# A change to a kernel

A Trainium2 kernel in raw Bass. Each change is traced through the code before it is run; then its result is given, and at the end why.

## The inputs

From the reference program:

~~~python
kernel_name = 'mk_decoder_postln_d1_seqx_r4_7d43ac'
~~~

The reference program's inputs, by name, type and shape:

~~~text
x: float32 [32, 256, 256]
ctx_1024: float32 [32, 256, 256]
mask_BxSxS2_bf0: bool [32, 256, 256]
L0_attn_lmlg: float32 [256]
L0_attn_theta: float32 [256]
L0_attn_last_conv_init: float32 [256]
L0_xattn_Wq: float32 [256, 256]
L0_xattn_bq: float32 [256]
L0_xattn_Wk: float32 [256, 256]
L0_xattn_bk: float32 [256]
L0_xattn_Wv: float32 [256, 256]
L0_xattn_bv: float32 [256]
L0_xattn_ln_g: float32 [256]
L0_xattn_ln_b: float32 [256]
L0_ffn_scale: float32 [256]
L0_ffn_centroids: float32 [8, 256]
L0_ffn_up_w: float32 [8, 256, 1024]
L0_ffn_down_w: float32 [8, 512, 256]
~~~

## The kernel

This version passes the check below. Parts that the changes do not touch are left out, as marked.

~~~python
import numpy as np
import concourse.bass as bass
from concourse import mybir
from contextlib import ExitStack
F32 = mybir.dt.float32
F32R = mybir.dt.float32r
BF16 = mybir.dt.bfloat16
U32 = mybir.dt.uint32
I32 = mybir.dt.int32
ALU = mybir.AluOpType
ACT = mybir.ActivationFunctionType
AX = mybir.AxisListType
P = 128
SEQ, TOK, C = 32, 256, 256
NCH = C // P
NTC = TOK // P
H = 16
DH = C // H
HPC = H // NCH
E, HID = 8, 512
HCH = HID // P
UPW, DNW = NCH * 2 * HID, HCH * C
LN_EPS, RMS_EPS = 1e-5, 1e-6
ROWW = C + 2
CAP = SEQ * TOK + P
PAD = E * CAP
NTILES = SEQ * TOK // P + E - 1
SETUP_DVE = 23
CENT_SQ = 20
PICK = 6
SLOT = 6
PARAMS = 13
UP_STEPS = (-2, -1, 0, 1, 2, 3, SEQ - 1, SEQ)
UNROLL = 8
NOID = 1 << 20
STACK = 3 * DH
AUG = STACK + 1
TWO_PI_A = 6.28125
TWO_PI_B = float(np.float32(2 * np.pi - TWO_PI_A))
TWO_PI_C = float(np.float32(2 * np.pi - TWO_PI_A - TWO_PI_B))
ROUND = 1.5 * 2 ** 23
class Item:
    def __init__(self, i, k):
        self.i, self.k = i, k
        self.runtime = not isinstance(i, int)
    def __add__(self, d):
        return Item(self.i, self.k + d)
    def __sub__(self, d):
        return Item(self.i, self.k - d)
    def mod(self, m):
        return self.k % m
    def times(self, c, j=0):
        return self.i * (UNROLL * c) + (self.k * c + j) if self.runtime else self.k * c + j
    def uses(self, m):
        return self.i * (UNROLL // m) + (self.k // m + 1) if self.runtime else self.k // m + 1
    def edge(self):
        return not 5 <= self.k < SEQ - 3
    def within(self, lo, hi):
        return self.runtime or lo <= self.k < hi
def build(nc, x, ctx_in, lmlg, theta, last_conv, Wq, bq, Wk, bk, Wv, bv, ln_g, ln_b, ffn_scale, centroids, up_w, down_w, out):
    stack = ExitStack()
    with stack:
        def sb(name, shape, dt=F32):
            return stack.enter_context(nc.sbuf_tensor(name, shape, dt))
        def bank(name, scope=stack):
            return scope.enter_context(nc.psum_tensor(name, [P, 512], F32))
        def sem(name):
            return stack.enter_context(nc.semaphore(name))
        q_dram = nc.dram_tensor("q_pieces", (2, NCH, 2, P, TOK), F32)
        k_dram = nc.dram_tensor("k_pieces", (2, NCH, 2, P, TOK), F32)
        m_dram = nc.dram_tensor("neg_max", (2, 2, HPC, TOK), F32)
        buckets = nc.dram_tensor("buckets", (PAD + P, ROWW), F32)
# ... lines 73 to 83 left out
        def sb1(name, shape, dt=F32):
            return phase1.enter_context(nc.sbuf_tensor(name, shape, dt))
        with phase1:
# ... lines 87 to 122 left out
            VW = DH + 1
# ... lines 124 to 173 left out
            def wait(eng, name, item, per=1, j=None):
                if not item.runtime and item.k >= SEQ:
                    item, j = Item(0, SEQ - 1), per
                wait_value(eng, name, item.times(per, per if j is None else j))
            def wait_value(eng, name, v):
                sm = s[name] if isinstance(name, str) else name
                if isinstance(v, int):
                    if v > 0:
                        eng.wait_ge(sm, v)
                else:
                    eng.wait_ge(sm, v)
                    after_register_wait(eng)
            def wait_ring(eng, sm, item, ring, per):
                if not item.runtime:
                    while item.k >= SEQ:
                        item = item - ring
                wait_value(eng, sm, item.uses(ring) * per)
            def after_register_wait(eng):
                if eng.engine in (mybir.EngineType.Pool, mybir.EngineType.SP):
                    eng.sem_inc(s["pool_waits" if eng.engine == mybir.EngineType.Pool else "sp_waits"], 1)
            def steps(eng, body):
                for n in range(-2, SEQ + 3):
                    body(Item(0, n))
            def active(item):
                return item.within(0, SEQ)
# ... lines 199 to 201 left out
            def bcast(v):
                return v.rearrange("(a n) -> a n", a=1).to_broadcast([P, C])
            @block.sync
            def _(sp):
                def load_x(item):
                    if not active(item):
                        return
                    p = item.mod(2)
                    wait(sp, "u_ok", item - 2)
                    sp.dma_start(xt[:, p], x_v[:, bass.ds(item.times(NTC), NTC), :]).then_inc(x_in[p], 16)
                def load_context(item):
                    if not active(item):
                        return
                    p = item.mod(2)
                    wait(sp, "ctT_pe", item - 2)
                    sp.dma_start(ct[:, p], c_v[:, bass.ds(item.times(NTC), NTC), :]).then_inc(ctx_in_s[p], 16)
                def write_neg(item, half):
                    if not active(item):
                        return
                    p = item.mod(2)
                    wait(sp, "neg_ok", item, 2, half + 1)
                    wait(sp, neg_in[half], item - 2, 16)
                    sp.dma_start(m_dram[p, half], nm_row[:, :].bitcast(F32)).then_inc(s["neg_out"], 16)
                def read_neg(item, half):
                    if not active(item):
                        return
                    p = item.mod(2)
                    wait(sp, "neg_out", item, 32, 16 * half + 16)
                    sp.dma_start(q_st[64 * p + STACK:64 * p + AUG, half * HPC:(half + 1) * HPC, :].bitcast(F32),
                                 m_dram[p, half:half + 1]).then_inc(neg_in[half], 16)
                def write_piece(item, dram, w, piece, out):
                    if active(item):
                        sp.dma_start(dram[item.mod(2), :, w].rearrange("o p t -> p o t"), piece[:, :, :].bitcast(F32))\
                            .then_inc(out[item.mod(2)], 16)
                def read_stack(item, half, st, dram, out, once, twice):
                    if not active(item):
                        return
                    p = item.mod(2)
                    b = 64 * p
                    wait_ring(sp, out[p], item, 2, 32)
                    wait(sp, "t_pe", item - 2, H, HPC * (half + 1))
                    hs = slice(half * HPC, (half + 1) * HPC)
                    pieces = dram[p, half].rearrange("w (c h) t -> (w c) h t", h=HPC)
                    sp.dma_start(st[b + once:b + once + DH, hs, :].bitcast(F32), pieces[0:DH]).then_inc(stack_in[half], 16)
                    sp.dma_start(st[b + twice:b + twice + 2 * DH, hs, :].bitcast(F32), pieces).then_inc(stack_in[half], 16)
                def read_q(item, half):
                    read_stack(item, half, q_st, q_dram, q_out, 0, DH)
                def read_k(item, half):
                    read_stack(item, half, k_st, k_dram, k_out, 2 * DH, 0)
# ... lines 251 to 258 left out
                for dst, src in ((bq_sb, bq), (bk_sb, bk), (scale_col, ffn_scale)):
                    sp.dma_start(dst[:, :], src.rearrange("(o p) -> p o", p=P), allow_slow_non_contiguous=True).then_inc(s["params"], 16)
                for dst, src in ((g_bc[:, :], ln_g), (b_bc[:, :], ln_b), (scale_bc[:, :], ffn_scale)):
                    sp.dma_start(dst, bcast(src)).then_inc(s["params"], 16)
                sp.dma_start(bv_bc, bcast(bv)).then_inc(s["params"], 16)
                sp.dma_start(cent, centroids).then_inc(s["params"], 16)
                def ups(e):
                    dst = up_sb[:, e * UPW:(e + 1) * UPW].bitcast(F32).rearrange("p (o n) -> p o n", o=NCH)
                    sp.dma_start(dst, up_w[e].rearrange("(o p) n -> p o n", p=P)).then_inc(s["ups"], 16)
                def step(t):
                    nxt = t + 1
                    load_x(t + 3)
                    load_context(t + 3)
                    write_neg(t - 1, 1)
                    read_neg(t - 1, 1)
                    if active(nxt):
                        for half in range(2):
                            wait(sp, stack_in[half], nxt - 2, 64)
                        wait(sp, "q_ok", nxt, 4, 2)
                    write_piece(nxt, q_dram, 0, q_hi, q_out)
                    if active(nxt):
                        wait(sp, "q_cut", nxt)
                    write_piece(nxt, q_dram, 1, q_lo, q_out)
                    read_q(nxt, 0)
                    if active(nxt):
                        wait(sp, "k_ok", nxt, 4, 2)
                    write_piece(nxt, k_dram, 0, k_hi, k_out)
                    if active(nxt):
                        wait(sp, "k_cut", nxt)
                    write_piece(nxt, k_dram, 1, k_lo, k_out)
                    write_neg(t, 0)
                    read_k(nxt, 0)
                    read_neg(t, 0)
                    read_q(nxt, 1)
                    read_k(nxt, 1)
                    if t.k in UP_STEPS:
                        ups(UP_STEPS.index(t.k))
# ... lines 296 to 298 left out
                for p in range(2):
                    sp.wait_ge(scat[p], 16 * NTC * SEQ // 2)
            @block.gpsimd
            def _(pool):
# ... lines 303 to 310 left out
                g.memset(before[:, :], 1.0).then_inc(s["setup_pool"], 1)
                g.memset(k_st[:, :, :].bitcast(F32), 1.0).then_inc(s["setup_pool"], 1)
                g.memset(v_aug[:, :, :, :], 1.0).then_inc(s["setup_pool"], 1)
                g.memset(state[:, 1], 0.0).then_inc(s["setup_pool"], 1)
                g.memset(pad_row[:, :], 0.0).then_inc(s["setup_pool"], 1)
                g.iota(ids[:, :, :], pattern=[[TOK, SEQ], [P, NTC]], base=0, channel_multiplier=1).then_inc(s["setup_pool"], 1)
                g.iota(expert_no[:, :, :], pattern=[[0, NTC], [1, E]], base=0, channel_multiplier=0,
                       allow_small_or_imprecise_dtypes=True).then_inc(s["setup_pool"], 1)
                g.iota(filled[:, :], pattern=[[CAP, E]], base=0, channel_multiplier=0,
                       allow_small_or_imprecise_dtypes=True).then_inc(s["setup_pool"], 1)
                g.memset(bv_cut[:, :], 0.0).then_inc(s["setup_pool"], 1)
                pool.wait_ge(s["setup_pool"], 12)
# ... lines 323 to 332 left out
                def conv_products(item):
                    if not active(item):
                        return
                    wait(pool, "conv", item - 1, 5)
                    g.tensor_tensor(by_re[:, :, :, :], state[:, 0].unsqueeze(1).to_broadcast(both), pair_b, ALU.mult).then_inc(s["conv"], 1)
                def conv_real(item):
                    if not active(item):
                        return
                    wait(pool, "conv", item, 5, 1)
                    wait(pool, "u_ok", item - 1)
                    g.tensor_tensor(state[:, 0], by_re[:, 1], state[:, 1], ALU.subtract).then_inc(s["conv"], 1)
                def conv_imag(item, j):
                    if not active(item):
                        return
                    if j == 0:
                        wait(pool, "conv", item, 5, 2)
                        g.tensor_tensor(state[:, 1], state[:, 1], re_b, ALU.mult).then_inc(s["conv"], 1)
                    else:
                        wait(pool, "conv", item, 5, 3)
                        g.tensor_tensor(state[:, 1], state[:, 1], by_re[:, 0], ALU.add).then_inc(s["conv"], 1)
                def conv_input(item):
                    if not active(item):
                        return
                    wait_ring(pool, x_in[item.mod(2)], item, 2, 16)
                    wait(pool, "conv", item, 5, 4)
                    g.tensor_tensor(state[:, 0], state[:, 0], xt[:, item.mod(2)], ALU.add).then_inc(s["conv"], 1)
                def rstd(item, ready, per, mv, rs, done):
                    if not active(item):
                        return
                    wait(pool, ready, item, per)
                    g.tensor_scalar(rs[:, 0], mv[:, :, 1], LN_EPS, None, ALU.add).then_inc(s[done], 1)
                    wait(pool, done, item, 2, 1)
                    g.tensor_tensor(rs[:, 1], rs[:, 0], neg_half[:, :].to_broadcast([P, NTC]), ALU.pow).then_inc(s[done], 1)
                def rms(item):
                    if not active(item):
                        return
                    p = item.mod(2)
                    wait(pool, "rstd2", item, 2)
                    wait_ring(pool, scat[p], item - 2, 2, 16 * NTC)
                    g.tensor_tensor(ms2[:, 0], mv2[:, :, 1], rs2[:, 1], ALU.mult).then_inc(s["rms"], 1)
                    wait(pool, "rms", item, 4, 1)
                    g.tensor_tensor(ms2[:, 1], ms2[:, 0], rs2[:, 1], ALU.mult).then_inc(s["rms"], 1)
                    wait(pool, "rms", item, 4, 2)
                    g.tensor_scalar(ms2[:, 2], ms2[:, 1], RMS_EPS, None, ALU.add).then_inc(s["rms"], 1)
                    wait(pool, "rms", item, 4, 3)
                    g.tensor_tensor(row[:, p, :, C], ms2[:, 2], neg_half[:, :].to_broadcast([P, NTC]), ALU.pow).then_inc(s["rms"], 1)
                def weigh(item):
                    if not active(item):
                        return
                    wait(pool, "x2_ok", item, 2)
                    wait(pool, "nx_ok", item - 1, 2)
                    g.tensor_tensor(xw[:, :, :], row[:, item.mod(2), :, 0:C], scale_bc[:, :].unsqueeze(1).to_broadcast([P, NTC, C]),
                                    ALU.mult).then_inc(s["xw_ok"], 1)
                def offset(item):
                    if not active(item):
                        return
                    wait(pool, "nx_ok", item, 2)
                    wait(pool, "pick", item - 1, PICK, 2)
                    g.tensor_tensor(dist[:, 0], cent_norm[:, :].unsqueeze(1).to_broadcast([P, NTC, E]),
                                    nx[:, :].unsqueeze(2).to_broadcast([P, NTC, E]), ALU.add).then_inc(s["offset"], 1)
                def cut(item, src, hi, lo, ready, done, out):
                    if not active(item):
                        return
                    wait(pool, ready, item, 4)
                    wait_ring(pool, out[(item - 1).mod(2)], item - 1, 2, 32)
                    g.tensor_tensor(lo[:, :, :], src, hi[:, :, :].bitcast(F32), ALU.subtract).then_inc(s[done], 1)
                def step(t):
                    n, a, b = t + 1, t - 2, t - 3
                    first = t.k < 0
                    if first:
                        rstd(t + 2, "ln1", 4, mv1, rs1, "rstd1")
                    conv_products(t + 3)
                    weigh(b)
                    if active(a):
                        wait(pool, "x1_ok", a, 2)
                        wait(pool, "x1T_pe", a)
                        g.tensor_tensor(x1[:, a.mod(4)], x1[:, a.mod(4)], b_bc[:, :].unsqueeze(1).to_broadcast([P, NTC, C]),
                                        ALU.add).then_inc(s["x1b_ok"], 1)
                    cut(n, q32[:, :, :], q_hi, q_lo, "q_ok", "q_cut", q_out)
                    offset(b)
                    conv_real(t + 3)
                    if not first:
                        rstd(t + 2, "ln1", 4, mv1, rs1, "rstd1")
                    conv_imag(t + 3, 0)
                    cut(n, k32[:, :, :], k_hi, k_lo, "k_ok", "k_cut", k_out)
                    conv_imag(t + 3, 1)
                    rstd(a, "lnx", 4, mvx, rsx, "rstdx")
                    if active(b):
                        p = b.mod(2)
                        wait(pool, "slot_ok", b, SLOT)
                        wait(pool, "id_ok", b)
                        wait(pool, "rms", b, 4)
                        for c in range(NTC):
                            g.indirect_dma_start(out=buckets[:, :], out_offset=bass.IndirectOffsetOnAxis(ap=slot[:, p, c:c + 1], axis=0),
                                                 in_=row[:, p, c, :], in_offset=None, bounds_check=PAD - 1,
                                                 oob_is_err=False).then_inc(scat[p], 16)
                    conv_input(t + 3)
                    rstd(a, "ln2", 4, mv2, rs2, "rstd2")
                    rms(a)
                conv_products(Item(0, 0))
                conv_real(Item(0, 0))
                conv_imag(Item(0, 0), 0)
                conv_imag(Item(0, 0), 1)
                conv_input(Item(0, 0))
                steps(pool, step)
            @block.scalar
            def _(act):
                a_ = nc.scalar
                act.wait_ge(s["angles_in"], 2 * 16)
                a_.activation(lm_t, lm_t, ACT.Exp).then_inc(s["setup_act"], 1)
                act.wait_ge(s["setup_act"], 1)
                a_.activation(decay_re, lm_t, ACT.Exp, scale=-1.0).then_inc(s["setup_act"], 1)
                act.wait_ge(s["setup_dve"], 8)
                a_.activation(trig[:, 0], angle, ACT.Sin).then_inc(s["setup_act"], 1)
                a_.activation(trig[:, 1], angle2, ACT.Sin).then_inc(s["setup_act"], 1)
                def neg_round(item, half, b):
                    wait(act, "negT", item, 2, half + 1)
                    wait_value(act, "neg_out", item.times(32, 16 * half))
                    a_.activation(nm_row[:, :], M_ps[b][0:HPC, 0:TOK], ACT.Copy).then_inc(s["neg_ok"], 1)
                def copy_sums(item, pair):
                    wait(act, "pv", item, 4, 2 * pair + 2)
                    if pair == 0:
                        wait(act, "x_pe", item - 1, 2)
                    a_.activation(oT[:, 2 * pair:2 * pair + 2, :].rearrange("p g t -> p (g t)"), O_ps[:, :], ACT.Copy).then_inc(s["o_ev"], 1)
                def step(t):
                    prv, n, a, b = t - 1, t + 1, t - 2, t - 3
                    for h in range(H):
                        if active(prv):
                            wait(act, "t_pe", prv, H, h + 1)
                            if h % 4 == 0:
                                used = prv.times(4, h // 4 - 1) if h >= 8 else (prv - 1).times(4, h // 4 + 3)
                                wait_value(act, "pv", used)
                            a_.activation(probs[:, h % 8].rearrange("p k t -> p (k t)"), T_ps[h % 2][:, :], ACT.Exp,
                                          scale=DH ** -0.5).then_inc(s["exp_ok"], 1)
                        if h == 0:
                            if active(n):
                                wait(act, "x1T_pe", n)
                                wait(act, "q_pe", n - 1, 2)
                                a_.activation(x1T[:, :, :].rearrange("p o t -> p (o t)"), M_ps[0][:, :], ACT.Copy).then_inc(s["x1T_ok"], 1)
                        if h == 14 and active(n):
                            wait(act, "qn_pe", n)
                            wait(act, "oq_ok", n - 4, 2)
                            a_.activation(qn[:, n.mod(4)].rearrange("p c d -> p (c d)"), M_ps[2][:, :], ACT.Copy).then_inc(s["qn_ok"], 1)
                        if h == 15 and active(n + 1):
                            wait(act, "ctT_pe", n + 1)
                            wait(act, "v_pe", n, 2)
                            a_.activation(ctT[:, :, :].rearrange("p o t -> p (o t)"), M_ps[0][:, :], ACT.Copy).then_inc(s["ctT_ok"], 1)
                        if h == 1 and active(prv):
                            neg_round(prv, 1, 2)
                        if h == 9 and active(t):
                            neg_round(t, 0, 0)
                        if h == 2 and active(a):
                            copy_sums(a, 1)
                        if h == 3:
                            if active(n):
                                wait(act, "q_pe", n, 2)
                                wait(act, "qn_pe", n - 1)
                                wait_ring(act, q_out[(n - 1).mod(2)], n - 1, 2, 32)
# ... lines 491 to 502 left out
                        if h == 3 and active(b):
                            wait(act, "xnT_pe", b)
                            wait(act, "dist_pe", b - 1)
                            a_.activation(xnT[:, :, :].rearrange("p o t -> p (o t)"), M_ps[2][:, :], ACT.Copy).then_inc(s["xnT_ok"], 1)
                        if h == 13 and active(n):
                            wait(act, "v_pe", n, 2)
                            wait(act, "pv", n - 4, 4)
                            a_.activation(v_aug[:, n.mod(4), :, 0:H * VW].rearrange("p k (h w) -> p k h w", w=VW)[:, :, :, 0:DH],
                                          M_ps[1][:, :].rearrange("p (k h w) -> p k h w", k=NTC, w=DH), ACT.Relu).then_inc(s["v_ok"], 1)
                        if h == 4 and active(b):
                            wait(act, "xw_ok", b)
# ... lines 514 to 524 left out
            def _(pe):
# ... lines 526 to 537 left out
                def flip(dst, src):
                    for oc in range(NCH):
                        for tc in range(NTC):
                            last = t_.transpose(dst[:, oc * TOK + tc * P:oc * TOK + (tc + 1) * P], src[:, tc, oc * P:(oc + 1) * P], ident[:, :])
                    return last
                def neg_flip(item, half, b):
                    wait(pe, "max_ok", item, H, HPC * (half + 1))
                    for c in range(NTC):
                        last = t_.transpose(M_ps[b][0:HPC, c * P:(c + 1) * P], neg_max[:, item.mod(2), c, half * HPC:(half + 1) * HPC], ident[:, :])
                    last.then_inc(s["negT"], 1)
                def weighted_sum(item, grp):
                    wait(pe, "exp_ok", item, H, 4 * grp + 4)
                    if grp == 0:
                        wait(pe, "v_ok", item)
                    wait_value(pe, "o_ev", item.times(2, grp // 2))
                    for kc in range(NTC):
                        for j in range(4):
                            h = 4 * grp + j
                            last = t_.matmul(O_ps[32 * j:32 * j + 32, (grp % 2) * TOK:(grp % 2 + 1) * TOK],
                                             v_aug[:, item.mod(4), kc, h * VW:h * VW + 32], probs[:, h % 8, kc, :],
                                             start=(kc == 0), stop=(kc == NTC - 1))
                    last.then_inc(s["pv"], 1)
                def project(dst, w, xT, oc):
                    for ic in range(NCH):
                        last = t_.matmul(dst[:, oc * TOK:(oc + 1) * TOK], w[:, ic, oc * P:(oc + 1) * P], xT[:, ic, :],
                                         start=(ic == 0), stop=(ic == NCH - 1))
                    return last
                def step(t):
                    cur, prv, n, a, b = t, t - 1, t + 1, t - 2, t - 3
                    for h in range(H):
                        if active(cur):
                            if h % HPC == 0:
                                wait(pe, stack_in[h // HPC], cur, 64)
                            wait_value(pe, "max_ok", cur.times(H, h - 1))
                            base = 64 * cur.mod(2)
                            for c in range(NTC):
                                last = t_.matmul(S_ps[h % 2][:, c * TOK:(c + 1) * TOK], q_st[base:base + STACK, h, c * P:(c + 1) * P],
                                                 k_st[base:base + STACK, h, :], start=True, stop=True)
                            last.then_inc(s["s_pe"], 1)
                        if active(prv):
                            if h % HPC == 0:
                                wait(pe, neg_in[h // HPC], prv, 16)
                            wait_value(pe, "exp_ok", prv.times(H, h - 1))
                            base = 64 * prv.mod(2)
                            for c in range(NTC):
                                last = t_.matmul(T_ps[h % 2][:, c * TOK:(c + 1) * TOK], k_st[base:base + AUG, h, c * P:(c + 1) * P],
                                                 q_st[base:base + AUG, h, :], start=True, stop=True)
                            last.then_inc(s["t_pe"], 1)
                        if h == 0 and active(n):
                            wait(pe, "x1_ok", n, 2)
                            wait(pe, "ctT_ok", n)
                            flip(M_ps[0], x1[:, n.mod(4)]).then_inc(s["x1T_pe"], 1)
                        if h == 1:
                            if active(prv):
                                wait(pe, "qn_ok", t)
                                neg_flip(prv, 1, 2)
                            if active(a):
                                weighted_sum(a, 3)
                        if h in (2, 3) and active(n):
                            wait(pe, "x1T_ok", n)
                            project(M_ps[0], wq_sb, x1T, h - 2).then_inc(s["q_pe"], 1)
                        if h == 3 and active(b):
                            wait(pe, "x2_ok", b, 2)
                            wait(pe, "neg_ok", prv, 2)
                            if t.edge():
                                wait(pe, "slot_ok", b - 1, SLOT)
                            flip(M_ps[2], row[:, b.mod(2)]).then_inc(s["xnT_pe"], 1)
                        if h in (4, 5) and active(a):
                            c = h - 4
                            wait(pe, "o_ev", a, 2)
                            if c == 0:
                                wait(pe, "v_ok", t)
# ... lines 610 to 612 left out
                            else:
                                wait(pe, "q_ok", n, 4)
                                if t.edge():
                                    wait(pe, "ctT_ok", n)
                                    wait(pe, "neg_ok", prv, 2, 1)
                            for g4 in range(H // 4):
                                last = t_.transpose(M_ps[1 - c][:, g4 * P:(g4 + 1) * P], oT[:, g4, c * P:(c + 1) * P], ident[:, :])
# ... lines 620 to 664 left out
                        if h == 14 and active(n):
                            wait(pe, "slot_ok", b, SLOT, 3)
                            wait(pe, "q_ok", n, 4)
                            if t.edge():
                                wait(pe, "neg_ok", prv, 2)
                                wait(pe, "qn_ok", t)
                            for c in range(NTC):
# ... lines 672 to 677 left out
                        if h == 15 and active(n + 1):
                            nn = n + 1
                            wait_ring(pe, ctx_in_s[nn.mod(2)], nn, 2, 16)
                            wait(pe, "neg_ok", cur, 2, 1)
                            if t.edge():
                                wait(pe, "q_ok", n, 4)
# ... lines 684 to 687 left out
            def _(dve):
                v = nc.vector
                done = [0]
                def setup(ins):
                    done[0] += 1
                    ins.then_inc(s["setup_dve"], 1)
                    dve.wait_ge(s["setup_dve"], done[0])
# ... lines 695 to 709 left out
                for k in range(3):
                    at = slice(32 * k, 32 * k + 1)
                    setup(v.tensor_copy(bv_cut[at, :].rearrange("p (c d) -> p c d", c=NTC), bv_bc[at, :].unsqueeze(1).to_broadcast([1, NTC, C])))
                    if k < 2:
                        setup(v.tensor_copy(bv_bf, bv_bc))
                        setup(v.tensor_tensor(bv_bc, bv_bc, bv_bf, ALU.subtract))
                dve.wait_ge(s["setup_pe"], 1)
                ctv = centT[:, :, :].rearrange("p o e -> p (o e)")
                setup(v.tensor_scalar(ctv, M_ps[0][:, 0:NCH * E], -2.0, None, ALU.mult))
                setup(v.scalar_tensor_tensor(cent_sq[:, :, :].rearrange("p o e -> p (o e)"), ctv, 0.25, ctv, ALU.mult, ALU.mult))
                assert done[0] == CENT_SQ
                for o_ in range(NCH):
                    setup(v.tensor_scalar(centT[:, o_], centT[:, o_], scale_col[:, o_:o_ + 1], None, ALU.mult))
                dve.wait_ge(s["setup_pe"], 2)
                setup(v.tensor_copy(cent_norm[:, :], M_ps[1][:, 0:E]))
                assert done[0] == SETUP_DVE
                def stats(item, src, st, name):
                    for c in range(NTC):
                        v.bn_stats(st[:, c], src[:, c]).then_inc(s[name], 1)
                def moments(item, st, mv, name):
                    wait(dve, name, item, 4, 2)
                    dve.sem_inc(s["dve_waits"], 1)
                    for c in range(NTC):
                        v.bn_aggr(mv[:, c], st[:, c]).then_inc(s[name], 1)
                def step(t):
                    cur, prv, nn, a, b = t, t - 1, t + 2, t - 2, t - 3
                    for h in range(H):
                        if active(cur):
                            wait(dve, "s_pe", cur, H, h + 1)
                            if h == 0:
                                wait(dve, "negT", cur - 2, 2)
                            v.tensor_reduce(neg_max[:, cur.mod(2), :, h], S_ps[h % 2][:, :].rearrange("p (c t) -> p c t", c=NTC),
                                            AX.X, ALU.max, negate=True).then_inc(s["max_ok"], 1)
                        if h == 0 and active(b):
                            wait(dve, "rstd2", b, 2)
                            wait_ring(dve, scat[b.mod(2)], b - 2, 2, 16 * NTC)
                            for c in range(NTC):
                                v.tensor_scalar(row[:, b.mod(2), c, 0:C], y2[:, c], mv2[:, c, 0:1], rs2[:, 1, c:c + 1],
                                                ALU.subtract, ALU.mult).then_inc(s["x2_ok"], 1)
                            v.tensor_copy(row[:, b.mod(2), :, C + 1].bitcast(I32), ids[:, b.k]).then_inc(s["id_ok"], 1)
                        if h == 3 and active(nn):
                            wait(dve, "x1_ok", nn - 1, 2)
                            wait(dve, "conv", nn, 5)
                            wait_ring(dve, x_in[nn.mod(2)], nn, 2, 16)
                            v.scalar_tensor_tensor(u[:, :, :], state[:, 0], 1.0, xt[:, nn.mod(2)], ALU.add, ALU.mult).then_inc(s["u_ok"], 1)
                        if h == 4 and active(nn):
                            wait(dve, "u_ok", nn)
                            wait(dve, "rstd1", nn - 1, 2)
                            stats(nn, u, st1, "ln1")
                        if h == 5:
                            if active(a):
                                divide(a, 0, 0)
                            if active(nn):
                                moments(nn, st1, mv1, "ln1")
                            if active(a):
                                divide(a, 0, 1)
                        if h == 6 and active(b):
                            pick(b, 0)
                        if h == 7:
                            if active(a):
                                divide(a, 1, 0)
                            if active(b):
                                pick(b, 1)
                            if active(a):
# ... lines 774 to 812 left out
                        if h == 13 and active(nn):
                            wait(dve, "rstd1", nn, 2)
                            wait(dve, "y_ok", nn - 4, 4)
                            for c in range(NTC):
                                v.tensor_scalar(x1[:, nn.mod(4), c], u[:, c], mv1[:, c, 0:1], rs1[:, 1, c:c + 1],
                                                ALU.subtract, ALU.mult).then_inc(s["x1_ok"], 1)
                        if h == 13 and active(a):
                            wait(dve, "y_ok", a, 4)
# ... lines 821 to 823 left out
                def divide(a, c, stage):
                    src = M_ps[1 - c][:, :].rearrange("p (h w) -> p h w", w=32)
                    if stage == 0:
                        wait(dve, "x_pe", a, 2, c + 1)
                        v.reciprocal(rden[:, c], src[:, :, DH]).then_inc(s["o_ok"], 1)
                    else:
                        wait(dve, "o_ok", a, 4, 2 * c + 1)
                        v.tensor_tensor(o[:, c].rearrange("p (h w) -> p h w", w=DH), src[:, :, 0:DH],
                                        rden[:, c].unsqueeze(2).to_broadcast([P, H, DH]), ALU.mult).then_inc(s["o_ok"], 1)
                def add_queries(a, c):
                    if c == 0:
                        wait(dve, "qn_ok", a)
                    wait(dve, "o_ok", a, 4, 2 * c + 2)
                    v.tensor_tensor(oq[:, c].rearrange("p (o h w) -> p o h w", o=NCH, h=HPC),
                                    o[:, c].rearrange("p (o h w) -> p o h w", o=NCH, h=HPC),
                                    qn[:, a.mod(4), c].rearrange("p (o w h) -> p o h w", o=NCH, h=HPC),
                                    ALU.add).then_inc(s["oq_ok"], 1)
                def gain(a, c):
                    wait(dve, "lnx", a, 4, 3 + c)
                    v.scalar_tensor_tensor(y1[:, c], oq[:, c], mvx[:, c, 0:1], g_bc[:, :],
                                           ALU.subtract, ALU.mult).then_inc(s["y_ok"], 1)
                def pick(b, stage):
                    ch = choice[:, :].unsqueeze(2).to_broadcast([P, NTC, E])
# ... lines 847 to 853 left out
                    if stage == 1:
                        wait(dve, "pick", b, PICK, 2)
                        v.tensor_reduce(least[:, :], dist[:, 1], AX.X, ALU.min).then_inc(s["pick"], 1)
                    if stage == 2:
                        wait(dve, "pick", b, PICK, 3)
# ... lines 859 to 863 left out
                    if stage == 4:
                        wait(dve, "pick", b, PICK, 5)
                        v.tensor_reduce(choice[:, :], cand[:, 1], AX.X, ALU.min).then_inc(s["slot_ok"], 1)
                    if stage == 5:
                        wait(dve, "slot_ok", b, SLOT, 1)
                        v.tensor_tensor(onehot_bf[:, :, :], expert_no[:, :, :], ch, ALU.is_equal).then_inc(s["pick"], 1)
                def slots(b, stage):
# ... lines 871 to 880 left out
                    if stage == 2:
                        wait(dve, "slot_ok", b, SLOT, 4)
                        v.tensor_reduce(slot_f[:, :], place[:, 1], AX.X, ALU.add).then_inc(s["slot_ok"], 1)
                    if stage == 3:
                        wait(dve, "slot_ok", b, SLOT, 5)
                        wait_ring(dve, scat[b.mod(2)], b - 2, 2, 16 * NTC)
                        v.tensor_copy(slot[:, b.mod(2)], slot_f[:, :]).then_inc(s["slot_ok"], 1)
                steps(dve, step)
        def sb2(name, shape, dt=F32):
            return stack.enter_context(nc.sbuf_tensor(name, shape, dt))
        dn_sb = sb2("dn_sb", [P, E * DNW])
        up_hi = sb2("up_hi", [P, E * UPW], F32R)
        base = sb2("base", [1, E])
# ... lines 894 to 901 left out
        RING = 4
# ... lines 903 to 924 left out
        POOL_CUTS = 3
        def const_wait(eng):
            if eng.engine in (mybir.EngineType.Pool, mybir.EngineType.SP):
                eng.sem_inc(z["pool_waits" if eng.engine == mybir.EngineType.Pool else "sp_waits"], 1)
        def wait_value(eng, name, v):
            sm = z[name] if isinstance(name, str) else name
            if isinstance(v, int):
                if v > 0:
                    eng.wait_ge(sm, v)
            else:
                eng.wait_ge(sm, v)
                const_wait(eng)
        def wait(eng, name, item, per=1, j=None):
            wait_value(eng, name, item.times(per, per if j is None else j))
        def wait_ring(eng, sm, item, ring, per):
            wait_value(eng, sm, item.uses(ring) * per)
        def steps(eng, body):
            lead = 4
            loops = (NTILES - 2 - lead) // UNROLL
            for n in range(-2, lead):
                body(Item(0, n))
            with eng.Fori(0, loops) as i:
                for k in range(UNROLL):
                    body(Item(i, lead + k))
            for n in range(lead + UNROLL * loops, NTILES + 2):
                body(Item(0, n))
        def active(item):
            return item.within(0, NTILES)
        with nc.Block() as block:
# ... lines 954 to 964 left out
                def step(t):
                    n = t + 2
                    if active(n):
                        if n.runtime or n.k >= RING:
                            wait(sp, "token_ok", n - RING)
                        r = sp.value_load(tile_row[0:1, bass.ds(n.times(1), 1)], min_val=0, max_val=PAD)
                        sp.dma_start(xr[:, n.mod(RING), :], buckets[bass.ds(r, P), :]).then_inc(tile_in[n.mod(RING)], 16)
# ... lines 972 to 975 left out
            def _(pool):
                g = nc.gpsimd
                kw = dict(allow_small_or_imprecise_dtypes=True, channel_multiplier=0, base=0)
                g.iota(base[:, :], pattern=[[CAP, E]], **kw).then_inc(z["table_pool"], 1)
                g.iota(tno[:, :], pattern=[[1, NTILES]], **kw).then_inc(z["table_pool"], 1)
                for e in range(POOL_CUTS):
# ... lines 982 to 984 left out
                def step(t):
                    m, f = t - 1, t - 2
                    if active(f):
                        wait(pool, "res_ok", f)
                        wait(pool, "token_ok", f)
                        g.indirect_dma_start(out=out_rows, out_offset=bass.IndirectOffsetOnAxis(ap=token[:, f.mod(2):f.mod(2) + 1], axis=0),
                                             in_=res[:, f.mod(2), :], in_offset=None, bounds_check=SEQ * TOK - 1,
                                             oob_is_err=False).then_inc(sent[f.mod(2)], 16)
                    if active(m):
                        wait(pool, "ln3", m, 2)
                        g.tensor_scalar(rs3[:, 0:1], mv3[:, 1:2], LN_EPS, None, ALU.add).then_inc(z["rstd3"], 1)
                        wait(pool, "rstd3", m, 2, 1)
                        g.tensor_tensor(rs3[:, 1:2], rs3[:, 0:1], neg_half[:, :], ALU.pow).then_inc(z["rstd3"], 1)
# ... lines 998 to 1004 left out
                def step(t):
                    m, n = t - 1, t + 1
                    if active(m):
                        wait(act, "gT_pe", m)
                        wait(act, "y_pe", m - 2)
                        a_.activation(gT[:, m.mod(2)], GT_ps[:, :], ACT.Copy).then_inc(z["gT_ok"], 1)
                    if active(t):
                        wait(act, "g_pe", t)
                        wait(act, "gated_ok", m)
                        a_.activation(gate[:, :], G_ps[:, :], ACT.Silu).then_inc(z["gate_ok"], 1)
                    if active(n):
                        wait(act, "xsT_pe", n)
                        wait(act, "a_pe", n - 2)
                        a_.activation(xsT[:, n.mod(2), 0], XT_ps[:, 0:NCH * P], ACT.Copy).then_inc(z["xsT_hi"], 1)
# ... lines 1019 to 1027 left out
                def up(ps, xT, off):
                    terms = [(w, src, c) for c in range(NCH) for w, src in ((0, up_hi), (0, up_sb), (1, up_hi))]
                    for k, (w, src, c) in enumerate(terms):
                        last = t_.matmul(ps[:, :], xT[:, w, c * P:(c + 1) * P], src[:, bass.ds(off + c * 2 * HID, HID)],
                                         start=(k == 0), stop=(k == len(terms) - 1))
                    return last
                def step(t):
                    m, n = t - 1, t + 1
                    if active(m):
                        wait(pe, "gated_ok", m)
                        wait(pe, "gT_ok", m - 1)
                        for c in range(HCH):
                            last = t_.transpose(GT_ps[:, c * P:(c + 1) * P], gated[:, c * P:(c + 1) * P], ident[:, :])
                        last.then_inc(z["gT_pe"], 1)
                    if active(t):
                        off = pe.value_load(tile_up[0:1, bass.ds(t.times(1), 1)], min_val=0, max_val=(E - 1) * UPW)
                        wait(pe, "xsT_lo", t)
                        wait(pe, "gate_ok", m)
                        up(G_ps, xsT[:, t.mod(2)], off + HID).then_inc(z["g_pe"], 1)
                    if active(n):
                        wait(pe, "xs_ok", n)
                        wait(pe, "xsT_lo", t)
                        for c in range(NCH):
                            last = t_.transpose(XT_ps[:, c * P:(c + 1) * P], xs[:, c * P:(c + 1) * P], ident[:, :])
                        last.then_inc(z["xsT_pe"], 1)
                    if active(t):
                        wait(pe, "gated_ok", m)
                        up(A_ps, xsT[:, t.mod(2)], off).then_inc(z["a_pe"], 1)
                    if active(m):
                        off = pe.value_load(tile_dn[0:1, bass.ds(m.times(1), 1)], min_val=0, max_val=(E - 1) * DNW)
                        wait(pe, "gT_ok", m)
                        wait(pe, "y2_ok", m - 1)
                        for c in range(HCH):
                            last = t_.matmul(Y_ps[:, 0:C], gT[:, m.mod(2), c * P:(c + 1) * P], dn_sb[:, bass.ds(off + c * C, C)],
                                             start=(c == 0), stop=(c == HCH - 1))
                        last.then_inc(z["y_pe"], 1)
# ... lines 1064 to 1068 left out
                def setup(ins):
                    done[0] += 1
                    ins.then_inc(z["table"], 1)
                    dve.wait_ge(z["table"], done[0])
# ... lines 1073 to 1097 left out
                def step(t):
                    m, n, f = t - 1, t + 1, t - 2
                    if active(f):
                        wait(dve, "rstd3", f, 2)
                        wait_ring(dve, sent[f.mod(2)], f - 2, 2, 16)
                        v.tensor_scalar(res[:, f.mod(2)], y[:, :], mv3[:, 0:1], rs3[:, 1:2],
                                        ALU.subtract, ALU.mult).then_inc(z["res_ok"], 1)
                    if active(n):
                        wait(dve, "xsT_hi", n)
                        v.tensor_tensor(xsT[:, n.mod(2), 1], XT_ps[:, 0:NCH * P], xsT[:, n.mod(2), 0].bitcast(F32), ALU.subtract).then_inc(z["xsT_lo"], 1)
                    if active(t):
                        wait(dve, "gate_ok", t)
                        wait(dve, "a_pe", t)
                        wait(dve, "gT_pe", m)
                        v.tensor_tensor(gated[:, :], A_ps[:, :], gate[:, :], ALU.mult).then_inc(z["gated_ok"], 1)
                    nn = t + 2
                    if active(nn):
                        wait_ring(dve, tile_in[nn.mod(RING)], nn, RING, 16)
                        wait(dve, "xsT_pe", n)
                        v.scalar_tensor_tensor(xs[:, :], xr[:, nn.mod(RING), 0:C], xr[:, nn.mod(RING), C:C + 1], scale_bc[:, :],
                                               ALU.mult, ALU.mult).then_inc(z["xs_ok"], 1)
                    if active(m):
                        wait(dve, "y_pe", m)
                        wait(dve, "res_ok", f)
                        v.scalar_tensor_tensor(y[:, :], xr[:, m.mod(RING), 0:C], 2.0, Y_ps[:, 0:C],
                                               ALU.mult, ALU.add).then_inc(z["y2_ok"], 1)
                        wait(dve, "y2_ok", m)
                        v.bn_stats(st3[:, :], y[:, :]).then_inc(z["ln3"], 1)
                        wait_ring(dve, sent[m.mod(2)], m - 2, 2, 16)
                        v.tensor_copy(token[:, m.mod(2):m.mod(2) + 1], xr[:, m.mod(RING), C + 1:C + 2].bitcast(U32)).then_inc(z["token_ok"], 1)
                        wait(dve, "ln3", m, 2, 1)
                        dve.sem_inc(z["dve_waits"], 1)
                        v.bn_aggr(mv3[:, :], st3[:, :]).then_inc(z["ln3"], 1)
                steps(dve, step)
TABLE = 23
_INS = ["x", "ctx_1024", "L0_attn_lmlg", "L0_attn_theta", "L0_attn_last_conv_init", "L0_xattn_Wq", "L0_xattn_bq",
        "L0_xattn_Wk", "L0_xattn_bk", "L0_xattn_Wv", "L0_xattn_bv", "L0_xattn_ln_g", "L0_xattn_ln_b",
        "L0_ffn_scale", "L0_ffn_centroids", "L0_ffn_up_w", "L0_ffn_down_w"]
_BY_CHANNEL = {"L0_xattn_Wq", "L0_xattn_bq", "L0_xattn_Wk", "L0_xattn_bk"}
def kernel(**inputs):
# ... lines 1138 to 1141 left out
    for name in _INS:
# ... lines 1143 to 1148 left out
        args.append(nc.dram_tensor(f"in_{name}", a.shape, mybir.dt.from_np(a.dtype), kind="ExternalInput").ap())
    args.append(nc.dram_tensor("out_0", (SEQ, TOK, C), F32, kind="ExternalOutput").ap())
# ... lines 1151 to 1154 left out
~~~

## The check

Each version is built for the chip and then run in the instruction-level simulator with its race detector on. The run must end, and the outputs must be finite and agree with the reference within bounds. A version can fail by a data race, a semaphore race, a deadlock, NaN or inf, wrong values, a read of memory that it has not written, or a refusal by the build. The simulator fills memory that was never written with NaN and refuses most reads of bytes that still belong to an earlier tile.

## Change 1, to the kernel above

~~~diff
--- before.py
+++ after.py
@@ -454,16 +454,21 @@
                     if pair == 0:
                         wait(act, "x_pe", item - 1, 2)
                     a_.activation(oT[:, 2 * pair:2 * pair + 2, :].rearrange("p g t -> p (g t)"), O_ps[:, :], ACT.Copy).then_inc(s["o_ev"], 1)
+                def exponentials(prv, h):
+                    if not active(prv):
+                        return
+                    wait(act, "t_pe", prv, H, h + 1)
+                    if h % 4 == 0:
+                        used = prv.times(4, h // 4 - 1) if h >= 8 else (prv - 1).times(4, h // 4 + 3)
+                        wait_value(act, "pv", used)
+                    a_.activation(probs[:, h % 8].rearrange("p k t -> p (k t)"), T_ps[h % 2][:, :], ACT.Exp,
+                                  scale=DH ** -0.5).then_inc(s["exp_ok"], 1)
                 def step(t):
                     prv, n, a, b = t - 1, t + 1, t - 2, t - 3
                     for h in range(H):
-                        if active(prv):
-                            wait(act, "t_pe", prv, H, h + 1)
-                            if h % 4 == 0:
-                                used = prv.times(4, h // 4 - 1) if h >= 8 else (prv - 1).times(4, h // 4 + 3)
-                                wait_value(act, "pv", used)
-                            a_.activation(probs[:, h % 8].rearrange("p k t -> p (k t)"), T_ps[h % 2][:, :], ACT.Exp,
-                                          scale=DH ** -0.5).then_inc(s["exp_ok"], 1)
+                        if h % 2 == 0:
+                            exponentials(prv, h)
+                            exponentials(prv, h + 1)
                         if h == 0:
                             if active(n):
                                 wait(act, "x1T_pe", n)
@@ -562,27 +567,35 @@
                         last = t_.matmul(dst[:, oc * TOK:(oc + 1) * TOK], w[:, ic, oc * P:(oc + 1) * P], xT[:, ic, :],
                                          start=(ic == 0), stop=(ic == NCH - 1))
                     return last
+                def scores(cur, h):
+                    if not active(cur):
+                        return
+                    if h % HPC == 0:
+                        wait(pe, stack_in[h // HPC], cur, 64)
+                    wait_value(pe, "max_ok", cur.times(H, h - 1))
+                    base = 64 * cur.mod(2)
+                    for c in range(NTC):
+                        last = t_.matmul(S_ps[h % 2][:, c * TOK:(c + 1) * TOK], q_st[base:base + STACK, h, c * P:(c + 1) * P],
+                                         k_st[base:base + STACK, h, :], start=True, stop=True)
+                    last.then_inc(s["s_pe"], 1)
+                def transposed_scores(prv, h):
+                    if not active(prv):
+                        return
+                    if h % HPC == 0:
+                        wait(pe, neg_in[h // HPC], prv, 16)
+                    wait_value(pe, "exp_ok", prv.times(H, h - 1))
+                    base = 64 * prv.mod(2)
+                    for c in range(NTC):
+                        last = t_.matmul(T_ps[h % 2][:, c * TOK:(c + 1) * TOK], k_st[base:base + AUG, h, c * P:(c + 1) * P],
+                                         q_st[base:base + AUG, h, :], start=True, stop=True)
+                    last.then_inc(s["t_pe"], 1)
                 def step(t):
                     cur, prv, n, a, b = t, t - 1, t + 1, t - 2, t - 3
                     for h in range(H):
-                        if active(cur):
-                            if h % HPC == 0:
-                                wait(pe, stack_in[h // HPC], cur, 64)
-                            wait_value(pe, "max_ok", cur.times(H, h - 1))
-                            base = 64 * cur.mod(2)
-                            for c in range(NTC):
-                                last = t_.matmul(S_ps[h % 2][:, c * TOK:(c + 1) * TOK], q_st[base:base + STACK, h, c * P:(c + 1) * P],
-                                                 k_st[base:base + STACK, h, :], start=True, stop=True)
-                            last.then_inc(s["s_pe"], 1)
-                        if active(prv):
-                            if h % HPC == 0:
-                                wait(pe, neg_in[h // HPC], prv, 16)
-                            wait_value(pe, "exp_ok", prv.times(H, h - 1))
-                            base = 64 * prv.mod(2)
-                            for c in range(NTC):
-                                last = t_.matmul(T_ps[h % 2][:, c * TOK:(c + 1) * TOK], k_st[base:base + AUG, h, c * P:(c + 1) * P],
-                                                 q_st[base:base + AUG, h, :], start=True, stop=True)
-                            last.then_inc(s["t_pe"], 1)
+                        if h % 2 == 0:
+                            for head in (h, h + 1):
+                                scores(cur, head)
+                                transposed_scores(prv, head)
                         if h == 0 and active(n):
                             wait(pe, "x1_ok", n, 2)
                             wait(pe, "ctT_ok", n)
@@ -731,22 +744,20 @@
                     dve.sem_inc(s["dve_waits"], 1)
                     for c in range(NTC):
                         v.bn_aggr(mv[:, c], st[:, c]).then_inc(s[name], 1)
+                def maxima(cur, h):
+                    if not active(cur):
+                        return
+                    wait(dve, "s_pe", cur, H, h + 1)
+                    if h == 0:
+                        wait(dve, "negT", cur - 2, 2)
+                    v.tensor_reduce(neg_max[:, cur.mod(2), :, h], S_ps[h % 2][:, :].rearrange("p (c t) -> p c t", c=NTC),
+                                    AX.X, ALU.max, negate=True).then_inc(s["max_ok"], 1)
                 def step(t):
                     cur, prv, nn, a, b = t, t - 1, t + 2, t - 2, t - 3
                     for h in range(H):
-                        if active(cur):
-                            wait(dve, "s_pe", cur, H, h + 1)
-                            if h == 0:
-                                wait(dve, "negT", cur - 2, 2)
-                            v.tensor_reduce(neg_max[:, cur.mod(2), :, h], S_ps[h % 2][:, :].rearrange("p (c t) -> p c t", c=NTC),
-                                            AX.X, ALU.max, negate=True).then_inc(s["max_ok"], 1)
-                        if h == 0 and active(b):
-                            wait(dve, "rstd2", b, 2)
-                            wait_ring(dve, scat[b.mod(2)], b - 2, 2, 16 * NTC)
-                            for c in range(NTC):
-                                v.tensor_scalar(row[:, b.mod(2), c, 0:C], y2[:, c], mv2[:, c, 0:1], rs2[:, 1, c:c + 1],
-                                                ALU.subtract, ALU.mult).then_inc(s["x2_ok"], 1)
-                            v.tensor_copy(row[:, b.mod(2), :, C + 1].bitcast(I32), ids[:, b.k]).then_inc(s["id_ok"], 1)
+                        if h % 2 == 0:
+                            maxima(cur, h)
+                            maxima(cur, h + 1)
                         if h == 3 and active(nn):
                             wait(dve, "x1_ok", nn - 1, 2)
                             wait(dve, "conv", nn, 5)
~~~

### Trace

1. Hunks in order.
   - ACT hunk: the inline exponential of head h becomes `exponentials(prv, h)`, called for h and h + 1 at even h. It touches `T_ps[0..1]`, `probs[:, 0..7]`, `t_pe`, `pv` and `exp_ok`.
   - PE hunk: the two inline score products become `scores` and `transposed_scores`, issued as a pair at even h. It touches `S_ps`, `T_ps`, `q_st`, `k_st`, `stack_in`, `neg_in`, `max_ok`, `exp_ok`, `s_pe` and `t_pe`.
   - DVE hunk: the inline reduction becomes `maxima`, called for h and h + 1 at even h. It touches `S_ps`, `neg_max`, `s_pe`, `negT` and `max_ok`. The same hunk deletes the block `if h == 0 and active(b):`, which touches `row`, `y2`, `mv2`, `rs2`, `ids`, `rstd2`, `scat`, `x2_ok` and `id_ok`.

2. ACT pairing against PE: can the pair wait on itself? `transposed_scores(prv, h)` waits `exp_ok` at 16·prv + h − 1, which means head h − 2 is done, the last user of `T_ps[h % 2]`.
   - For the pair (0, 1) the values are 16·prv − 1 and 16·prv, both owed to the previous item.
   - For (4, 5) they are heads 2 and 3, the previous pair on ACT.
   - For (14, 15) they are heads 12 and 13.
   ACT's head h + 1 waits `t_pe` at h + 2, which PE raises within the same pair. PE needs nothing from ACT's current pair, so no cycle arises.

3. `probs` slots: head h + 1 is now issued directly after head h. The `pv` wait sits at h % 4 == 0.
   - For h = 4 it is `(prv-1).times(4, 4)`: group 3 of the previous item has been read, which covers slots 4 to 7.
   - For h = 8 it is 4·prv + 1: group 0 of this item, covering slots 0 to 3.
   Each pair lies inside one group of four, so heads 5 and 9 are covered by the wait before them on the same queue. The `weighted_sum(a, 3)` call at PE h = 1 precedes the pair (4, 5), so the h = 4 wait can be met. The call for group 0 of `prv` is in left-out lines. In the unchanged order it had to precede PE's head 10, whose product needs exponential 8. Anything issued by h = 9 still precedes the new pair at h = 10. That closes.

4. Score banks: `scores(cur, h)` waits `max_ok` at 16·cur + h − 1, so head h − 2 has left `S_ps[h % 2]`. On DVE, `maxima(cur, h + 1)` needs `s_pe` at h + 2. PE issues that after `transposed_scores(prv, h)`, whose exponential wait belongs to the earlier pair. At h = 8 there is also `wait(pe, neg_in[1], prv, 16)`. It comes through `write_neg(t - 1, 1)` and `read_neg(t - 1, 1)`, fed by `neg_round(prv, 1, 2)` at ACT h = 1 and `neg_flip` at PE h = 1. Both precede h = 8. At h = 0, `neg_in[0]` of `prv` comes from `neg_round` at h = 9 of the step before. The pairing closes on engines, banks and semaphores.

5. `neg_max`: the wait on `negT` for `cur - 2` stays at h == 0 and precedes all sixteen writes of the item on the DVE queue. The semaphore value is 2·(cur − 1), meaning both halves of the item that used the same slot have been flipped. The reduction's operands are the same as before, as are those of the other moved instructions, so legality does not change.

6. The deleted DVE block: is it restored anywhere? It held
   `v.tensor_scalar(row[:, b.mod(2), c, 0:C], y2[:, c], ...).then_inc(s["x2_ok"], 1)` for c = 0 and 1, and
   `v.tensor_copy(row[:, b.mod(2), :, C + 1].bitcast(I32), ids[:, b.k]).then_inc(s["id_ok"], 1)`.
   The new lines of the hunk are only `maxima` and its two calls. No added line in the other hunks names `x2_ok`, `id_ok` or `ids`. After the change, no printed line increments either semaphore.

7. Could a left-out line raise `x2_ok`? In the unchanged kernel the block gives NTC = 2 increments per item. The consumers ask for `wait(pool, "x2_ok", item, 2)`, which is value 2·item + 2. The block therefore supplied the whole count, and another incrementer would have let `weigh` pass before `row` was ready. Likewise `wait(pool, "id_ok", b)` asks for item + 1 against one increment per item. The printed counts leave no room for a second source.

8. First consumers by hand. Pool runs `steps` from t = −2, and `weigh(b)` has b = t − 3.
   - For t = −2 to 2, `weigh` returns at once, because b.k is negative and `active` is false.
   - At t = 3, b = 0: after `conv_products(6)`, `wait(pool, "x2_ok", item, 2)` becomes `pool.wait_ge(x2_ok, 2)`. The semaphore stands at 0 and nobody raises it, so Pool stops here.
   On PE at t = 3, h = 3, `wait(pe, "x2_ok", b, 2)` asks for the same value 2 and stops as well. `flip(M_ps[2], row[...])` is never issued. The scatters later in Pool's step are behind the blocked queue and would also wait on `id_ok` at 1.

9. How the rest stalls: with PE stopped at t = 3, h = 3, the pair (4, 5) is never issued, so `s_pe` stays short. DVE then stops at the latest at `maxima(cur, 4)`, and ACT waits for `xnT_pe` of item 0 at h = 3, which only the unissued flip raises. SP ends at `sp.wait_ge(scat[p], 16 * NTC * SEQ // 2)` if not earlier. No engine holds work that would release another.

10. Could something fail before t = 3? The deletion also drops the waits `rstd2` and `scat` and the write to `row`.
    - Every printed reader of `row[..., 0:C]` sits behind the `x2_ok` wait: `weigh` and the flip into `M_ps[2]`. The scatter is behind the halted Pool. No unwritten bytes of `row` are read by the printed code.
    - `rms(0)` at t = 2 writes only `row[:, p, :, C]` after `rstd2`, as before.
    - `mv2` and `y2` for item 1 belong to step t = 3. Their lines are partly left out, but DVE stalls by `maxima(3, 4)`, and those statistics follow `gain` of the same step, which needs this step's PE work: `divide` waits `x_pe` of item a = 1, raised after PE's stalled point.
    - Steps −2 to 4 are edge steps by `not 5 <= self.k < SEQ - 3`, so the extra PE waits are all present and no interior shortcut is exercised before the stop.

11. Weighing: the pairing itself holds up in the printed lines. The removed block takes away the only source of `x2_ok` and `id_ok`, while the waits on both remain. The Pool wait for value 2 at t = 3 is reached on every schedule and can never be met. The Trainium skill's debugging page names unsatisfiable semaphore waits among the usual reasons for a hang. No race or NaN is found ahead of it. The forecast is a deadlock in step t = 3, with Pool and PE both waiting for `x2_ok`.

Verdict before the run: it deadlocks (chance of passing: 2 in 100).

### Result

The version deadlocked.

~~~text
DeadlockException: Deadlock detected!
simulate(): machine quiescent with 9 timeline(s) still parked — deadlock:
  The program has branches, so an instruction said to be still to come may never run.
  Core 0: PE is stuck at I-6381 (EventSemaphore, just before kernel.py:546): x2_ok (Sem158) is 0 and must be >= 2. Nothing found on this core adds to it.
  Core 0: PL is stuck at I-1499 (TensorTensor, kernel.py:384): x2_ok (Sem158) is 0 and must be >= 2. Nothing found on this core adds to it.
  Core 0: SP is stuck at I-219 (DMACopy, kernel.py:234): q_cut (Sem126) is 4 and must be >= 5. PL I-1505 (TensorTensor, kernel.py:398) would add 1, but comes 4 instructions after I-1499, where PL is stuck; 27 more instructions would add to it.
  Core 0: ACT is stuck at I-3399 (Activation, kernel.py:511): xnT_pe (Sem163) is 0 and must be >= 1. PE I-6385 (Matmult, kernel.py:546) would add 1, but comes 4 instructions after I-6381, where PE is stuck; 31 more instructions would add to it.
  Core 0: DVE is stuck at I-13155 (TensorReduce, kernel.py:753): s_pe (Sem136) is 52 and must be >= 53. PE I-6388 (Matmult, kernel.py:578) would add 1, but comes 6 instructions after I-6381, where PE is stuck; 459 more instructions would add to it.
~~~

## Trying a fix

Step 8 found it: PE at I-6381 and Pool at I-1499 both need `x2_ok` at 2, it stands at 0, and nothing adds to it. The DVE hunk deleted its producer, together with that of `id_ok`; both must return before DVE's third maximum.

~~~diff
--- before.py
+++ after.py
@@ -759,4 +759,11 @@
                             maxima(cur, h)
                             maxima(cur, h + 1)
+                        if h == 0 and active(b):
+                            wait(dve, "rstd2", b, 2)
+                            wait_ring(dve, scat[b.mod(2)], b - 2, 2, 16 * NTC)
+                            for c in range(NTC):
+                                v.tensor_scalar(row[:, b.mod(2), c, 0:C], y2[:, c], mv2[:, c, 0:1], rs2[:, 1, c:c + 1],
+                                                ALU.subtract, ALU.mult).then_inc(s["x2_ok"], 1)
+                            v.tensor_copy(row[:, b.mod(2), :, C + 1].bitcast(I32), ids[:, b.k]).then_inc(s["id_ok"], 1)
                         if h == 3 and active(nn):
                             wait(dve, "x1_ok", nn - 1, 2)
~~~

The restored block gives two `x2_ok` and one `id_ok` per item, the counts its consumers ask for. It now follows the maxima of heads 0 and 1, which need only work of earlier steps, and precedes PE's wait at h = 3. The pairing stays. The remaining risk is an interior step whose left-out wait relied on the finer interleaving: PE at odd h now learns of less ACT and DVE work through `exp_ok` and `max_ok`. Chance of passing: 86 in 100.

The patched version passed the check.

The run confirms that the restored block cures the fault with the pairing kept; the patched version was not run on a chip. Of the change it takes back only the deletion of the block.

Two phrases of the try are wrong on order. The block need not come before the third maximum: heads 2 and 3 could also come first. For `x2_ok` the limit is `maxima(cur, 4)`; in the printed lines `id_ok` is asked for only at Pool's scatter, behind its wait for `slot_ok`. Nor do the maxima of heads 0 and 1 need only work of earlier steps: `wait(dve, "s_pe", cur, H, h + 1)` needs this step's products. The risk named in left-out waits did not show.

## Why change 1 failed

A wait for more than its semaphore holds never ends when no incrementer remains; the code and the message both show it. Before the change, the block ran on DVE after the maximum of head 0, and the waits of Pool and PE for that item's rows could be met. A chip would hang too: the Trainium skill's debugging page lists unsatisfiable semaphore waits as a cause of hangs.

The trace in hindsight. Steps 6 to 8 decided it: the removed block, its increment count and the first waits at t = 3.

Step 7 inferred from counts that no left-out line raises `x2_ok`; the message confirms it. For `id_ok` the message is silent, since Pool stops earlier.

Step 9 left SP open, "if not earlier"; SP stops earlier, at `q_cut`. Its places for DVE and ACT agree with the message.

Step 3 leaned on left-out lines for the group 0 call; the patched version passes with the pairing, so that order closes. Step 10 leaned on them for the `y2` statistics before the stop, and the run of the change showed no failure ahead of the deadlock.

To carry over. When a refactor moves inline code into helpers, match each removed line to an added one, and for each `then_inc` that does not come back check that the increments left still reach the values that the remaining waits ask for.
